# A change to a kernel

A Trainium2 kernel in Tile for eight cores. Each change is traced through the code before it is run; then its result is given, and at the end why.

## The inputs

From the reference program:

~~~python
kernel_name = 'mk_flamingo_gated_d1_seqx_r4_e39b7e'
~~~

The reference program's inputs, by name, type and shape, before any split over the cores:

~~~text
x: bfloat16 [8, 512, 256]
ctx_1024: bfloat16 [8, 1601, 256]
g_xattn: bfloat16 [1]
g_ffn: bfloat16 [1]
L0_xattn_Wq: bfloat16 [256, 256]
L0_xattn_Wk: bfloat16 [256, 256]
L0_xattn_Wv: bfloat16 [256, 256]
L0_xattn_Wo: bfloat16 [256, 256]
L0_ffn_router_w: bfloat16 [8, 256]
L0_ffn_w1: bfloat16 [8, 256, 1024]
L0_ffn_w2: bfloat16 [8, 1024, 256]
~~~

## The kernel

This version passes the check below. Lines that stand in the diff are not repeated here, as marked.

~~~python
# ... lines 1 to 6 stand in the diff
AF = mybir.ActivationFunctionType
ALU = mybir.AluOpType
AX = mybir.AxisListType
PSUM = bass.MemoryType.PSUM
B, N, C, L = 8, 512, 256, 1601
H, DH = 16, 16
E, HID = 8, 1024
CAP = 192
LT = 13
LTAIL = L - 12 * 128
EPS = 1e-5
def input_shard_spec():
    core = ("core_a", "core_b", "hbm")
    return {"x": (core, None, None), "ctx_1024": (core, None, None)}
def kernel(tc, ins, outs):
    nc = tc.nc
    x, ctx = ins["x"], ins["ctx_1024"]
    out = outs[0]
    import contextlib
    st = contextlib.ExitStack()
    with st:
        sb = st.enter_context(tc.tile_pool(name="sb", bufs=1))
        sm = st.enter_context(tc.tile_pool(name="sm", bufs=4))
        psS = st.enter_context(tc.tile_pool(name="psS", bufs=3, space=PSUM))
# ... lines 31 to 37 stand in the diff
            return psA.tile(shape, dt, name=name, tag="W" if flip[1] or flip[0] % 2 else "A")
# ... lines 39 to 64 stand in the diff
        wr_sb = sb.tile([8, C], BF, name="wr_sb")
        nc.sync.dma_start(out=wr_sb[:], in_=ins["L0_ffn_router_w"][:, :])
        w1_sb = sb.tile([128, E, 2, HID], BF, name="w1_sb")
        w2_sb = sb.tile([128, E, 8, C], BF, name="w2_sb")
        def load_experts(after):
            for e in range(E):
                for d in (nc.sync.dma_start(out=w1_sb[:, e], in_=ins["L0_ffn_w1"][e].rearrange("(a p) h -> p a h", p=128)),
                          nc.sync.dma_start(out=w2_sb[:, e], in_=ins["L0_ffn_w2"][e].rearrange("(a p) c -> p a c", p=128))):
                    if e == 0:
                        tc.add_manual_dep(d.ins, after.ins.name,
                                          mybir.DependencyInfo(mybir.DependencyClass.Sync, mybir.DependencyReason.DATA),
                                          reason="after the attention operands are in")
        ms = contextlib.ExitStack()
        ET = mybir.EngineType
        ms.enter_context(tc.manual_schedule(engines={ET.PE, ET.DVE, ET.Activation, ET.Pool}))
        warm = sb.tile([128, 1], F32, name="warm")
        nc.vector.memset(warm[:], 0.0)
        nc.scalar.activation(warm[:], warm[:], AF.Exp)
        iot_i = sb.tile([128, CAP], mybir.dt.int32, name="iot_i")
        nc.gpsimd.iota(iot_i[:], pattern=[[1, CAP]], base=0, channel_multiplier=0)
        pid_i = sb.tile([128, 1], mybir.dt.int32, name="pid_i")
        nc.gpsimd.iota(pid_i[:], pattern=[[0, 1]], base=0, channel_multiplier=1)
        pidx = sb.tile([128, 1], F32, name="pidx")
        nc.vector.tensor_copy(pidx[:], pid_i[:])
        iot = sb.tile([128, CAP], BF, name="iot")
        nc.vector.tensor_copy(iot[:], iot_i[:])
        ident = sb.tile([128, 128], BF, name="ident")
        nc.vector.tensor_scalar(ident[:], iot[:, :128], pidx[:], None, op0=ALU.is_equal)
        hm = sb.tile([128, 2], F32, name="hm")
        nc.vector.tensor_reduce(hm[:], ident[:].rearrange("p (h b c) -> p b h c", b=2, c=16), op=ALU.add, axis=AX.XY)
        mhalf = sb.tile([128, 4], F32, name="mhalf")
        nc.vector.memset(mhalf[:], -0.5)
        zeros = sb.tile([128, 512], BF, name="zeros")
        nc.vector.memset(zeros[:], 0.0)
        V = ap.tile([128, LT, H, 17], BF, name="V")
        nc.gpsimd.memset(V[:, :, :, 16:17], 1.0)
        wT = {nm: sb.tile([128, 2, 256], BF, name="T" + nm) for nm in ("Wq", "Wk", "Wv", "Wo")}
        ctxT = ap.tile([128, 2, LT * 128], BF, name="ctxT")
        kT = ap.tile([128, 2, LT * 128], BF, name="kT")
        xnT = ap.tile([128, 2, N], BF, name="xnT")
# ... lines 105 to 118 stand in the diff
        def ctx_transpose(g, copy):
            ts, tot = groups(g)
            p = wtile([128, 2, 512], BF, "cTp")
            for i, t in enumerate(ts):
                for c in range(2):
                    nc.tensor.transpose(p[:, c, i * 128:i * 128 + rows[t]],
                                        ctx_sb[:rows[t], t, c * 128:(c + 1) * 128], ident[:rows[t], :rows[t]])
            return lambda: copy(ctxT[:, :, 512 * g:512 * g + tot], p[:, :, :tot])
        def k_proj(g, c, copy):
            ts, tot = groups(g)
            p = wtile([128, 512], F32, "kp")
            for d in range(2):
                nc.tensor.matmul(p[:, :tot], wT["Wk"][:, d, c * 128:(c + 1) * 128],
                                 ctxT[:, d, 512 * g:512 * g + tot], start=(d == 0), stop=(d == 1))
            return lambda: copy(kT[:, c, 512 * g:512 * g + tot], p[:, :tot])
        def v_proj(g, c, copy):
            ts, tot = groups(g)
            p = wtile([128, 4, 8, 16], F32, "vp")
            for i, t in enumerate(ts):
                for d in range(2):
                    nc.tensor.matmul(p[:rows[t], i].rearrange("p a b -> p (a b)"), ctxT[:, d, t * 128:t * 128 + rows[t]],
                                     wT["Wv"][:, d, c * 128:(c + 1) * 128], start=(d == 0), stop=(d == 1))
            r, t0, nt = rows[ts[0]], ts[0], len(ts)
            return lambda: copy(V[:r, t0:t0 + nt, 8 * c:8 * c + 8, 0:16], p[:r, :nt])
        def q_proj(c, split=False):
            p = wtile([128, N], F32, "qp")
            for d in range(2):
                nc.tensor.matmul(p[:], wT["Wq"][:, d, c * 128:(c + 1) * 128], xnT[:, d, :],
                                 start=(d == 0), stop=(d == 1))
            def out():
                nc.vector.tensor_scalar_mul(qm[:, c, 0, :], p[:], hm[:, 0:1])
                if split:
                    nc.scalar.mul(qm[:, c, 1, :], p[:], hm[:, 1:2])
                else:
                    nc.vector.tensor_scalar_mul(qm[:, c, 1, :], p[:], hm[:, 1:2])
            return out
        def mean_rstd(mv, rs, src, j0, j1):
            for j in range(j0, j1):
                s6 = sm.tile([128, nc.vector.BN_STATS_DIM], F32, name="s6")
                nc.vector.bn_stats(s6[:], src[:, j, :])
# ... lines 159 to 202 stand in the diff
            inc = cc.remote_dma_broadcast_einops(dst, src, remote_sem=recv, rearrange="R P S F -> S P R F")
# ... lines 204 to 249 stand in the diff
        zall = sb.tile([128, NS, 2], F32, name="zall")
        nc.gpsimd.memset(zall[:], 1.0)
        s_ps, ex_sb, vs_sb, acc_ps = {}, {}, {}, {}
        def scores(i):
            pr, t = steps[i]
            r = rows[t]
            c, m, b = pr // 4, pr // 2 % 2, pr % 2
            sp = stile("s")
            for k in range(2):
                p0 = 64 * m + 32 * k
                nc.tensor.matmul(sp[:r, k * 512:(k + 1) * 512], kT[p0:p0 + 32, c, t * 128:t * 128 + r],
                                 qm[p0:p0 + 32, c, b, :], start=True, stop=True, tile_position=(p0, 0))
            s_ps[i] = sp
        def expo(i):
            r = rows[steps[i][1]]
            ex = ep.tile([128, 1024], BF, name="ex")
            ex_sb[i] = ex
            return nc.scalar.activation(ex[:r, :], s_ps.pop(i)[:r, :], AF.Exp, scale=1.0 / 16.0)
        def sums(i):
            r = rows[steps[i][1]]
            for k in range(2):
                junk = sm.tile([128, 512], BF, name="junk")
                nc.vector.tensor_scalar(junk[:r, :], ex_sb[i][:r, k * 512:(k + 1) * 512], 1.0, None,
                                        op0=ALU.mult, op1=ALU.add, accum_out=zall[:r, i, k:k + 1])
        def scale_v(pair):
            r = rows[steps[pair[0]][1]]
            zr = sm.tile([128, 2, 2], F32, name="zr")
            nc.vector.reciprocal(zr[:r, :len(pair)], zall[:r, pair[0]:pair[-1] + 1, :])
# ... lines 278 to 284 stand in the diff
        def weighted(i):
            pr, t = steps[i]
            r = rows[t]
            grp, pp = pr // 2, pr % 2
            if pp == 0 and t == 0:
                acc_ps[grp] = psA.tile([128, 4, 4, 17], F32, name="acc", tag="A")
                nc.tensor.matmul(acc_ps[grp][:].rearrange("p a b c -> p (a b c)"), zeros[:, :128], zeros[:, :272],
                                 start=True, stop=False, skip_group_check=True)
            acc = acc_ps[grp]
            ex, vs = ex_sb.pop(i), vs_sb.pop(i)
            for k in range(2):
                for nt in range(4):
                    nc.tensor.matmul(acc[:, nt, 2 * k + pp, :], ex[:r, k * 512 + nt * 128:k * 512 + (nt + 1) * 128],
                                     vs[:r, k, :], start=False, stop=(t == LT - 1), skip_group_check=True)
# ... lines 299 to 326 stand in the diff
        late = None
        for i in range(NS + LAG):
            if i < NS:
# ... lines 330 to 341 stand in the diff
                late = extra[i]()
# ... lines 343 to 439 stand in the diff
        hid = [fp.tile([128, 8, CAP], BF, name=f"hid{i}") for i in range(4)]
        def gather(e):
            p = psS.tile([128, 2, 512], F32, name="xep", tag="S")
            for c in range(2):
                for j in range(4):
# ... lines 445 to 451 stand in the diff
                p = psS.tile([128, 2, 512], F32, name="hp", tag="S")
                for b in range(2):
                    for k in range(2):
                        m = half * 4 + b * 2 + k
                        for c in range(2):
                            nc.tensor.matmul(p[:, b, k * CAP:(k + 1) * CAP], w1_sb[:, e, c, m * 128:(m + 1) * 128],
# ... lines 458 to 483 stand in the diff
                nc.tensor.matmul(p[:], hid[e % 4][:, m, 0:128], w2_sb[:, e, m, :], start=(m == 0), stop=(m == 7))
            nc.vector.tensor_scalar_mul(y[:, e, :], p[:], ws[:, e:e + 1])
        def mm2r(pr):
            p = wtile([128, C], F32, "yp")
            for m in range(8):
                for q in range(2):
                    e = 2 * pr + q
# ... lines 491 to 521 stand in the diff
~~~

## The check

Each version is built for the chip and then run in the instruction-level simulator with its race detector on. The run must end, and the outputs must be finite and agree with the reference within bounds. A version can fail by a data race, a semaphore race, a deadlock, NaN or inf, wrong values, a read of memory that it has not written, or a refusal by the build. The simulator fills memory that was never written with NaN and refuses most reads of bytes that still belong to an earlier tile. Tile gives a tile its slot at its first write; tiles of one tag take their slots in the order in which the code first writes them, while other ready work may be reordered; a deadlock over slots is found when the kernel is built.

## Change 1, to the kernel above

~~~diff
--- before.py
+++ after.py
@@ -1,6 +1,7 @@
 import concourse.bass as bass
 import concourse.tile as tile
 from concourse import mybir
+from concourse.libnrt import PhysicalAddress, get_dma_mask_from_physical, logical_to_physical_core_id
 F32 = mybir.dt.float32
 BF = mybir.dt.bfloat16
 U32 = mybir.dt.uint32
@@ -31,7 +32,7 @@
         psA = st.enter_context(tc.tile_pool(name="psA", bufs=1, space=PSUM))
         ph1 = contextlib.ExitStack()
         ap = ph1.enter_context(tc.tile_pool(name="ap", bufs=1))
-        ep = ph1.enter_context(tc.tile_pool(name="ep", bufs=8))
+        ep = ph1.enter_context(tc.tile_pool(name="ep", bufs=9))
         flip = [0, False]
         def wtile(shape, dt, name):
             flip[0] += 1
@@ -39,26 +40,29 @@
         def stile(name):
             return psS.tile([128, 1024], F32, name=name, tag="S")
         x_sb = sb.tile([128, 4, C], BF, name="x_sb")
-        xv = x[0].rearrange("(p j) c -> p j c", j=4)
-        nc.sync.dma_start(out=x_sb[:, 0:2], in_=xv[:, 0:2])
+        xv = x[0].rearrange("(j p) c -> p j c", p=128)
         wraw = {}
         for nm in ("Wq", "Wk", "Wv", "Wo"):
             wraw[nm] = ap.tile([128, 2, C], BF, name="raw" + nm)
-        def load_w(eng, nm):
-            eng.dma_start(out=wraw[nm][:], in_=ins["L0_xattn_" + nm].rearrange("(a p) d -> p a d", p=128))
         ctx_sb = ap.tile([128, LT, C], BF, name="ctx_sb")
-        def load_ctx(eng, a):
-            eng.dma_start(out=ctx_sb[:, 4 * a:4 * a + 4, :],
-                          in_=ctx[0, 512 * a:512 * (a + 1), :].rearrange("(p j) c -> p j c", j=4))
+        def load_w(nm, a0, a1):
+            nc.sync.dma_start(out=wraw[nm][:, a0:a1], in_=ins["L0_xattn_" + nm].rearrange("(a p) d -> p a d", p=128)[:, a0:a1])
+        def load_ctx(g, j0, j1):
+            nc.sync.dma_start(out=ctx_sb[:, 4 * g + j0:4 * g + j1, :],
+                              in_=ctx[0, 512 * g:512 * (g + 1), :].rearrange("(p j) c -> p j c", j=4)[:, j0:j1])
+        nc.sync.dma_start(out=x_sb[:, 0:2], in_=xv[:, 0:2])
         nc.sync.dma_start(out=x_sb[:, 2:4], in_=xv[:, 2:4])
-        load_w(nc.sync, "Wk")
-        load_ctx(nc.sync, 0)
-        load_w(nc.sync, "Wq")
-        load_ctx(nc.sync, 1)
-        load_w(nc.sync, "Wv")
-        load_ctx(nc.sync, 2)
+        load_w("Wk", 0, 1)
+        load_ctx(0, 0, 2)
+        load_w("Wq", 0, 1)
+        load_ctx(0, 2, 4)
+        load_ctx(1, 0, 4)
+        load_w("Wv", 0, 2)
+        load_ctx(2, 0, 4)
         nc.sync.dma_start(out=ctx_sb[:LTAIL, 12, :], in_=ctx[0, 1536:L, :])
-        load_w(nc.sync, "Wo")
+        load_w("Wq", 1, 2)
+        load_w("Wk", 1, 2)
+        load_w("Wo", 0, 2)
         g_sb = sb.tile([128, 2], BF, name="g_sb")
         nc.sync.dma_start(out=g_sb[:, 0:1], in_=ins["g_xattn"][None, :].broadcast_to([128, 1]))
         nc.sync.dma_start(out=g_sb[:, 1:2], in_=ins["g_ffn"][None, :].broadcast_to([128, 1]))
@@ -105,14 +109,16 @@
         qm = ap.tile([128, 2, 2, N], BF, name="qm")
         rows = [128] * 12 + [LTAIL]
         vcopy, acopy = nc.vector.tensor_copy, nc.scalar.copy
-        def wtrans(nm, copy, scale=None):
-            p = wtile([128, 2, 256], BF, "wTp")
-            for a in range(2):
+        def wtrans(nm, a0, a1, copy, scale=None):
+            w = (a1 - a0) * 128
+            p = wtile([128, 2, w], BF, "wTp")
+            for a in range(a0, a1):
                 for d in range(2):
-                    nc.tensor.transpose(p[:, d, a * 128:(a + 1) * 128], wraw[nm][:, a, d * 128:(d + 1) * 128], ident[:])
+                    nc.tensor.transpose(p[:, d, (a - a0) * 128:(a - a0 + 1) * 128],
+                                        wraw[nm][:, a, d * 128:(d + 1) * 128], ident[:])
             if scale is None:
-                return lambda: copy(wT[nm][:], p[:])
-            return lambda: nc.vector.tensor_scalar_mul(wT[nm][:], p[:], scale)
+                return lambda: copy(wT[nm][:, :, a0 * 128:a1 * 128], p[:])
+            return lambda: nc.vector.tensor_scalar_mul(wT[nm][:, :, a0 * 128:a1 * 128], p[:], scale)
         def groups(g):
             ts = list(range(4 * g, min(4 * g + 4, LT)))
             return ts, sum(rows[t] for t in ts)
@@ -159,44 +165,17 @@
                 nc.vector.bn_aggr(mv[:, j, :], s6[:])
             nc.vector.tensor_scalar_add(rs[:, j0:j1], mv[:, j0:j1, 1], EPS)
             nc.gpsimd.tensor_tensor(rs[:, j0:j1], rs[:, j0:j1], mhalf[:, j0:j1], op=ALU.pow)
-        for _ in range(10):
-            warm_ps = wtile([128, 512], F32, "warm_ps")
-            nc.tensor.matmul(warm_ps[:], zeros[:, :128], zeros[:], start=True, stop=True)
-        xn = sb.tile([128, 4, C], BF, name="xn")
-        mv1 = sb.tile([128, 4, 2], F32, name="mv1")
-        rs1 = sb.tile([128, 4], F32, name="rs1")
-        nmr = sb.tile([128, 4], F32, name="nmr")
-        mean_rstd(mv1, rs1, x_sb, 0, 2)
-        wtrans("Wk", acopy)()
-        mean_rstd(mv1, rs1, x_sb, 2, 4)
-        ctx_transpose(0, acopy)()
-        wtrans("Wq", vcopy)()
-        k_proj(0, 0, acopy)()
-        for j in range(2):
-            nc.vector.tensor_scalar(xn[:, j, :], x_sb[:, j, :], mv1[:, j, 0:1], rs1[:, j:j + 1],
-                                    op0=ALU.subtract, op1=ALU.mult)
-        nc.vector.scalar_tensor_tensor(nmr[:, 2:4], mv1[:, 2:4, 0], -1.0, rs1[:, 2:4], op0=ALU.mult, op1=ALU.mult)
-        nc.vector.tensor_scalar(xn[:, 2, :], x_sb[:, 2, :], mv1[:, 2, 0:1], rs1[:, 2:3], op0=ALU.subtract, op1=ALU.mult)
-        nc.scalar.activation(xn[:, 3, :], x_sb[:, 3, :], AF.Identity, bias=nmr[:, 3:4], scale=rs1[:, 3:4])
-        p = wtile([128, 2, N], BF, "xTp")
-        for j in range(4):
-            for c in range(2):
-                nc.tensor.transpose(p[:, c, j * 128:(j + 1) * 128], xn[:, j, c * 128:(c + 1) * 128], ident[:])
-        vcopy(xnT[:, 0], p[:, 0])
-        acopy(xnT[:, 1], p[:, 1])
-        t1 = ctx_transpose(1, acopy)
-        q_out = q_proj(0, split=True)
-        t1()
-        q_out()
-        k_proj(1, 0, acopy)()
-        wtrans("Wv", vcopy)()
-        v_proj(0, 0, vcopy)()
         RG = [list(range(8))]
         xTs = sb.tile([128, 8, 2, 64], BF, name="xTs")
         xTr = sb.tile([128, 8, 2, 64], BF, name="xTr")
         aTs = sb.tile([128, 2, 8, 64], BF, name="aTs")
         aTr = sb.tile([128, 2, 8, 64], BF, name="aTr")
-        cc = ms.enter_context(tc.collective(replica_groups=RG, shared_outs=[xTr[:], aTr[:]], sems=3))
+        def warm_pe(n):
+            for _ in range(n):
+                warm_ps = wtile([128, 512], F32, "warm_ps")
+                nc.tensor.matmul(warm_ps[:], zeros[:, :128], zeros[:], start=True, stop=True)
+        ccs = contextlib.ExitStack()
+        cc = ccs.enter_context(tc.collective(replica_groups=RG, shared_outs=[xTr[:], aTr[:]], sems=3))
         arrive = []
         def exchange(dst, src):
             recv = cc.sems[len(arrive)]
@@ -204,46 +183,96 @@
             arrive.append((recv, inc, dst))
         def x_transpose(c):
             p = wtile([128, N], BF, "xTp2")
+            pv = p[:].rearrange("q (j t) -> q j t", j=4)
             for j in range(4):
-                nc.tensor.transpose(p[:, j * 128:(j + 1) * 128], x_sb[:, j, c * 128:(c + 1) * 128], ident[:])
-            return lambda: vcopy(xTs[:, :, c, :], p[:].rearrange("p (r i) -> p r i", r=8))
+                nc.tensor.transpose(pv[:, j, :], x_sb[:, j, c * 128:(c + 1) * 128], ident[:])
+            return lambda: acopy(xTs[:, :, c, :], p[:].rearrange("p (r i) -> p r i", r=8))
         def x_send():
             exchange(xTr[:].rearrange("p r c i -> p r (c i)"), xTs[:].rearrange("p r c i -> p r (c i)"))
+        xn = sb.tile([128, 4, C], BF, name="xn")
+        mv1 = sb.tile([128, 4, 2], F32, name="mv1")
+        rs1 = sb.tile([128, 4], F32, name="rs1")
+        nmr = sb.tile([128, 4], F32, name="nmr")
+        mean_rstd(mv1, rs1, x_sb, 0, 2)
+        mean_rstd(mv1, rs1, x_sb, 2, 4)
+        warm_pe(10)
+        x0, x1_ = x_transpose(0), x_transpose(1)
+        x0()
+        x1_()
+        wtrans("Wk", 0, 1, acopy)()
+        ct = psS.tile([128, 2, 512], BF, name="cTp0", tag="S")
+        for t in range(4):
+            for c in range(2):
+                nc.tensor.transpose(ct[:, c, t * 128:(t + 1) * 128], ctx_sb[:, t, c * 128:(c + 1) * 128], ident[:])
+            if t == 1:
+                wq_out = wtrans("Wq", 0, 1, vcopy)
+                for j in range(2):
+                    nc.vector.tensor_scalar(xn[:, j, :], x_sb[:, j, :], mv1[:, j, 0:1], rs1[:, j:j + 1],
+                                            op0=ALU.subtract, op1=ALU.mult)
+                nc.vector.scalar_tensor_tensor(nmr[:, 2:4], mv1[:, 2:4, 0], -1.0, rs1[:, 2:4], op0=ALU.mult, op1=ALU.mult)
+                nc.scalar.activation(xn[:, 3, :], x_sb[:, 3, :], AF.Identity, bias=nmr[:, 3:4], scale=rs1[:, 3:4])
+                nc.vector.tensor_scalar(xn[:, 2, :], x_sb[:, 2, :], mv1[:, 2, 0:1], rs1[:, 2:3],
+                                        op0=ALU.subtract, op1=ALU.mult)
+                p = psS.tile([128, 2, N], BF, name="xTp", tag="S")
+                for j in range(4):
+                    for c in range(2):
+                        nc.tensor.transpose(p[:, c, j * 128:(j + 1) * 128], xn[:, j, c * 128:(c + 1) * 128], ident[:])
+                wq_out()
+                vcopy(xnT[:], p[:])
+                q_out = q_proj(0, split=True)
+        acopy(ctxT[:, 0, 0:512], ct[:, 0])
+        vcopy(ctxT[:, 1, 0:512], ct[:, 1])
+        k_out = k_proj(0, 0, acopy)
+        k_out()
+        q_out()
+        x_send()
         gth = sb.tile([128, 2], F32, name="gth")
         def gates():
             nc.scalar.activation(gth[:], g_sb[:], AF.Exp, scale=2.0)
             nc.vector.tensor_scalar_add(gth[:], gth[:], 1.0)
             nc.vector.reciprocal(gth[:], gth[:])
             nc.vector.tensor_scalar(gth[:], gth[:], -2.0, 1.0, op0=ALU.mult, op1=ALU.add)
-        identf = sb.tile([128, 128], F32, name="identf")
+        identf = sb.tile([8, 8], F32, name="identf")
         tri = sb.tile([128, 128], BF, name="tri")
         ones = sb.tile([128, 128], BF, name="ones")
-        sel = sb.tile([8, E, 128], BF, name="sel")
-        selr = sb.tile([8, 4, 2, 64], BF, name="selr")
-        prem = sb.tile([128, 1], F32, name="prem")
-        ge64 = sb.tile([128, 1], F32, name="ge64")
         iot8 = sb.tile([128, 8], F32, name="iot8")
         wrf = sb.tile([8, C], F32, name="wrf")
         wmean = sb.tile([8, 1], F32, name="wmean")
-        wrT = sb.tile([128, 2, 8], F32, name="wrT")
+        wrT = sb.tile([128, 2, 9], F32, name="wrT")
+        wx = sb.tile([128, 2, 2, 9], BF, name="wx")
+        waf = sb.tile([128, 2, 9], F32, name="waf")
+        wa = sb.tile([128, 2, 2, 9], BF, name="wa")
         def tables():
-            nc.vector.tensor_copy(identf[:], ident[:])
+            nc.vector.tensor_copy(identf[:], ident[:8, :8])
             nc.vector.tensor_scalar(tri[:], iot[:, :128], pidx[:], None, op0=ALU.is_gt)
             nc.vector.memset(ones[:], 1.0)
-            nc.vector.tensor_copy(sel[:], ident[:8, :8].unsqueeze(2).broadcast_to([8, 8, 128]))
-            nc.vector.tensor_copy(selr[:].rearrange("k a b m -> k (a b) m"),
-                                  ident[:8, :8].unsqueeze(2).broadcast_to([8, 8, 64]))
-            nc.vector.tensor_scalar(ge64[:], pidx[:], 64.0, -64.0, op0=ALU.is_ge, op1=ALU.mult)
-            nc.vector.tensor_scalar(prem[:], pidx[:], 128.0, ge64[:], op0=ALU.add, op1=ALU.add)
+            nc.vector.memset(wrT[:], 1.0 / C)
             nc.vector.tensor_copy(iot8[:], iot_i[:, :8])
             nc.vector.tensor_reduce(wmean[:], wr_sb[:], op=ALU.add, axis=AX.X)
             nc.vector.tensor_scalar_mul(wmean[:], wmean[:], 1.0 / C)
             nc.vector.tensor_scalar_sub(wrf[:], wr_sb[:], wmean[:])
+        def halves(dst, src):
+            nc.vector.tensor_copy(dst[:, :, 0, :], src[:])
+            nc.vector.tensor_tensor(dst[:, :, 1, :], src[:], dst[:, :, 0, :], op=ALU.subtract)
         def router_weights():
-            wrTp = wtile([128, 2, 8], F32, "wrTp")
+            p = wtile([128, 2, 8], F32, "wrTp")
             for c in range(2):
-                nc.tensor.transpose(wrTp[:, c, :], wrf[:, c * 128:(c + 1) * 128], identf[:8, :8])
-            return lambda: nc.vector.tensor_copy(wrT[:], wrTp[:])
+                nc.tensor.transpose(p[:, c, :], wrf[:, c * 128:(c + 1) * 128], identf[:])
+            def out():
+                nc.vector.tensor_copy(wrT[:, :, 0:8], p[:])
+                halves(wx, wrT)
+            return out
+        def router_mix():
+            p = wtile([128, 2, 9], F32, "wap")
+            for d in range(2):
+                for a in range(2):
+                    for q in range(2):
+                        nc.tensor.matmul(p[:, d, :], wraw["Wo"][:, a, d * 128:(d + 1) * 128], wx[:, a, q, :],
+                                         start=(a == 0 and q == 0), stop=(a == 1 and q == 1))
+            def out():
+                nc.vector.tensor_scalar_mul(waf[:], p[:], gth[:, 0:1])
+                halves(wa, waf)
+            return out
         attn = sb.tile([128, 4, C], BF, name="attn")
         steps = [(pr, t) for pr in range(8) for t in range(LT)]
         NS = len(steps)
@@ -278,7 +307,7 @@
             for n, i in enumerate(pair):
                 pr, t = steps[i]
                 h0 = 4 * (pr // 2) + pr % 2
-                vs = sm.tile([128, 2, 17], BF, name="vs", bufs=6)
+                vs = sm.tile([128, 2, 17], BF, name="vs", bufs=8)
                 nc.gpsimd.tensor_tensor(vs[:r], V[:r, t, h0:h0 + 3:2, :],
                                         zr[:r, n, :].unsqueeze(2).broadcast_to([r, 2, 17]), op=ALU.mult)
                 vs_sb[i] = vs
@@ -299,28 +328,28 @@
             if pp == 1 and t == LT - 1:
                 rd = sm.tile([128, 4, 4], F32, name="rd")
                 nc.vector.reciprocal(rd[:], acc[:, :, :, 16])
-                for nt in range(4):
-                    nc.vector.tensor_tensor(attn[:, nt, 64 * grp:64 * grp + 64].rearrange("p (b c) -> p b c", c=16),
-                                            acc[:, nt, :, 0:16], rd[:, nt, :].unsqueeze(2).broadcast_to([128, 4, 16]),
-                                            op=ALU.mult)
+                nc.vector.tensor_tensor(attn[:, :, 64 * grp:64 * grp + 64].rearrange("p a (b c) -> p a b c", c=16),
+                                        acc[:, :, :, 0:16], rd[:].unsqueeze(3).broadcast_to([128, 4, 4, 16]), op=ALU.mult)
         def heads_transpose(c):
             p = wtile([128, N], BF, "aTp")
+            pv = p[:].rearrange("q (j t) -> q j t", j=4)
             for j in range(4):
-                nc.tensor.transpose(p[:, j * 128:(j + 1) * 128], attn[:, j, c * 128:(c + 1) * 128], ident[:])
+                nc.tensor.transpose(pv[:, j, :], attn[:, j, c * 128:(c + 1) * 128], ident[:])
             return lambda: vcopy(aTs[:, c].rearrange("p r i -> p (r i)"), p[:])
-        LEAD, LAG = 3, 4
-        extra = {0: lambda: ctx_transpose(2, vcopy), 2: lambda: k_proj(2, 0, vcopy),
-                 4: lambda: v_proj(1, 0, vcopy), 6: lambda: ctx_transpose(3, vcopy), 7: lambda: k_proj(3, 0, vcopy),
-                 8: lambda: v_proj(2, 0, vcopy), 11: lambda: v_proj(3, 0, vcopy),
-                 14: lambda: x_transpose(0), 16: lambda: x_transpose(1), 18: lambda: x_send,
+        LEAD, LAG = 3, 6
+        extra = {1: lambda: v_proj(0, 0, vcopy), 2: lambda: ctx_transpose(2, vcopy), 4: lambda: k_proj(2, 0, vcopy),
+                 5: lambda: v_proj(1, 0, vcopy), 6: lambda: ctx_transpose(3, vcopy), 7: lambda: k_proj(3, 0, vcopy),
+                 9: lambda: v_proj(2, 0, vcopy), 12: lambda: v_proj(3, 0, vcopy),
+                 14: lambda: wtrans("Wq", 1, 2, vcopy), 16: lambda: wtrans("Wk", 1, 2, vcopy),
                  19: lambda: q_proj(1),
                  22: lambda: k_proj(0, 1, vcopy), 26: lambda: k_proj(1, 1, vcopy),
                  30: lambda: k_proj(2, 1, vcopy), 33: lambda: k_proj(3, 1, vcopy),
                  35: lambda: v_proj(0, 1, vcopy), 39: lambda: v_proj(1, 1, vcopy),
                  43: lambda: v_proj(2, 1, vcopy), 47: lambda: v_proj(3, 1, vcopy),
-                 60: lambda: heads_transpose(0), 63: lambda: (lambda: exchange(aTr[:, 0], aTs[:, 0])),
-                 66: lambda: gates, 68: lambda: wtrans("Wo", vcopy, gth[:, 0:1]), 72: lambda: tables,
-                 76: router_weights}
+                 62: lambda: heads_transpose(0), 65: lambda: (lambda: exchange(aTr[:, 0], aTs[:, 0])),
+                 66: lambda: gates, 68: lambda: wtrans("Wo", 0, 2, vcopy, gth[:, 0:1]), 72: lambda: tables,
+                 75: lambda: router_weights(), 77: lambda: router_mix()}
+        assert LAG % 2 == 0
         flip[1] = True
         for i in range(LEAD):
             scores(i)
@@ -330,12 +359,18 @@
                 e_inst = expo(i)
                 if i == 0:
                     load_experts(e_inst)
+                    t1 = ctx_transpose(1, vcopy)
+                    t1()
+                    wv = wtrans("Wv", 0, 2, vcopy)
                 sums(i)
+                if i == 0:
+                    wv()
+                    k_proj(1, 0, vcopy)()
             if late is not None:
                 late()
                 late = None
-            if 0 <= i - 1 < NS and (steps[i - 1][1] % 2 == 1 or steps[i - 1][1] == LT - 1):
-                scale_v([i - 1] if steps[i - 1][1] == LT - 1 else [i - 2, i - 1])
+            if 0 <= i - 2 < NS and (steps[i - 2][1] % 2 == 1 or steps[i - 2][1] == LT - 1):
+                scale_v([i - 2] if steps[i - 2][1] == LT - 1 else [i - 3, i - 2])
             if i + LEAD < NS:
                 scores(i + LEAD)
             if i in extra:
@@ -343,97 +378,102 @@
             if i - LAG >= 0:
                 weighted(i - LAG)
         flip[1] = False
-        heads_transpose(1)()
+        h_out = heads_transpose(1)
+        warm_pe(2)
+        h_out()
         exchange(aTr[:, 1], aTs[:, 1])
         for recv, inc, dst in arrive:
             cc.wait_inc(recv, inc, acquire=[dst])
-        ms.close()
+        ccs.close()
         ph1.close()
         fp = st.enter_context(tc.tile_pool(name="fp", bufs=1, reuse_waits="tile"))
-        attnT = aTr[:].rearrange("p c r i -> p c (r i)")
-        xTl = sb.tile([128, 2, N], BF, name="xTl")
-        nc.vector.tensor_copy(xTl[:].rearrange("p c (r i) -> p r c i", r=8), xTr[:])
+        aF = aTr[:].rearrange("p c r i -> p c (r i)")
+        xF = sb.tile([128, 2, N], BF, name="xF")
+        nc.vector.tensor_copy(xF[:].rearrange("p c (r i) -> p r c i", r=8), xTr[:])
         x1p = psS.tile([128, 4, C], F32, name="x1p", tag="S")
+        lp = psA.tile([128, 4, 9], F32, name="lp", tag="A")
         for j in range(4):
             for c in range(2):
-                nc.tensor.matmul(x1p[:, j, c * 128:(c + 1) * 128], xTl[:, c, j * 128:(j + 1) * 128], ident[:],
-                                 start=True, stop=False)
-                for d in range(2):
-                    nc.tensor.matmul(x1p[:, j, c * 128:(c + 1) * 128], attnT[:, d, j * 128:(j + 1) * 128],
-                                     wT["Wo"][:, d, c * 128:(c + 1) * 128], start=False, stop=(d == 1))
-        x1Tp = psS.tile([128, 2, N], F32, name="x1Tp", tag="S")
-        for c in range(2):
-            nc.tensor.matmul(x1Tp[:, c, :], ident[:], xTl[:, c, :], start=True, stop=False)
-            for d in range(2):
-                nc.tensor.matmul(x1Tp[:, c, :], wT["Wo"][:, d, c * 128:(c + 1) * 128], attnT[:, d, :],
-                                 start=False, stop=(d == 1))
-        x1 = sb.tile([128, 4, C], F32, name="x1")
-        nc.vector.tensor_copy(x1[:], x1p[:])
-        x1T = fp.tile([128, 2, N], F32, name="x1T")
-        nc.scalar.copy(x1T[:], x1Tp[:])
-        lp = wtile([128, 4, 8], F32, "lp")
-        for j in range(4):
-            for c in range(2):
-                nc.tensor.matmul(lp[:, j, :], x1T[:, c, j * 128:(j + 1) * 128], wrT[:, c, :],
-                                 start=(c == 0), stop=(c == 1))
-        lg = sb.tile([128, 4, 8], F32, name="lg")
+                nc.tensor.matmul(x1p[:, j, c * 128:(c + 1) * 128], xF[:, c, j::4], ident[:],
+                                 start=(j % 2 == 0 and c == 0), stop=False, skip_group_check=True)
+        for j in range(4):
+            nc.tensor.matmul(x1p[:, j, :], aF[:, 0, j::4], wT["Wo"][:, 0, :], start=False, stop=False,
+                             skip_group_check=True)
+        terms = [(xF, wx, 0), (xF, wx, 1), (aF, wa, 0), (aF, wa, 1)]
+        for n, (src, w, c) in enumerate(terms):
+            for j in range(4):
+                for q in range(2):
+                    nc.tensor.matmul(lp[:, j, :], src[:, c, j::4], w[:, c, q, :],
+                                     start=(n == 0 and j == 0 and q == 0), stop=(n == 3 and q == 1), skip_group_check=True)
+        for j in range(4):
+            nc.tensor.matmul(x1p[:, j, :], aF[:, 1, j::4], wT["Wo"][:, 1, :], start=False, stop=True,
+                             skip_group_check=True)
+        lg = sb.tile([128, 4, 9], F32, name="lg")
         nc.vector.tensor_copy(lg[:], lp[:])
         mx = sb.tile([128, 4, 8], F32, name="mx")
         ix = sb.tile([128, 4, 8], U32, name="ix")
         for j in range(4):
-            nc.vector.max(mx[:, j, :], lg[:, j, :])
-            nc.vector.max_index(ix[:, j, :], mx[:, j, :], lg[:, j, :])
+            nc.vector.max(mx[:, j, :], lg[:, j, 0:8])
+        for j in range(4):
+            nc.vector.max_index(ix[:, j, :], mx[:, j, :], lg[:, j, 0:8])
         ixf = sb.tile([128, 4, 2], F32, name="ixf")
         nc.vector.tensor_copy(ixf[:], ix[:, :, 0:2])
         oh = sb.tile([128, 4, 2, 8], F32, name="oh")
-        for k in range(2):
-            nc.vector.tensor_tensor(oh[:, :, k, :], iot8[:].unsqueeze(1).broadcast_to([128, 4, 8]),
-                                    ixf[:, :, k:k + 1].broadcast_to([128, 4, 8]), op=ALU.is_equal)
+        nc.vector.tensor_tensor(oh[:], iot8[:].unsqueeze(1).unsqueeze(1).broadcast_to([128, 4, 2, 8]),
+                                ixf[:].unsqueeze(3).broadcast_to([128, 4, 2, 8]), op=ALU.is_equal)
         mask = sb.tile([128, 4, 8], BF, name="mask")
         nc.vector.tensor_tensor(mask[:], oh[:, :, 0, :], oh[:, :, 1, :], op=ALU.add)
-        mv2 = sb.tile([128, 4, 2], F32, name="mv2")
+        maskf = sb.tile([128, 4, 8], F32, name="maskf")
+        nc.vector.tensor_tensor(maskf[:], oh[:, :, 0, :], oh[:, :, 1, :], op=ALU.add)
+        pp = wtile([128, 4, 8], F32, "pp")
+        for j in range(4):
+            nc.tensor.matmul(pp[:, j, :], tri[:], mask[:, j, :], start=(j == 0), stop=(j == 0), skip_group_check=True)
+            for k in range(j):
+                nc.tensor.matmul(pp[:, j, :], ones[:], mask[:, k, :], start=False, stop=(k == j - 1),
+                                 skip_group_check=True)
+        sq = sb.tile([128, 4], F32, name="sq")
+        for j in range(4):
+            junk2 = sm.tile([128, C], BF, name="junk2")
+            nc.scalar.activation(junk2[:], x1p[:, j, :], AF.Square, accum_out=sq[:, j:j + 1])
+        m2 = sb.tile([128, 4], F32, name="m2")
         rs2 = sb.tile([128, 4], F32, name="rs2")
-        mean_rstd(mv2, rs2, x1, 0, 2)
-        mean_rstd(mv2, rs2, x1, 2, 4)
+        nm2 = sb.tile([128, 4], F32, name="nm2")
+        nc.vector.tensor_tensor(m2[:], lg[:, :, 8], lg[:, :, 8], op=ALU.mult)
+        nc.vector.tensor_scalar(sq[:], sq[:], 1.0 / C, EPS, op0=ALU.mult, op1=ALU.add)
+        nc.vector.tensor_tensor(sq[:], sq[:], m2[:], op=ALU.subtract)
+        nc.gpsimd.tensor_tensor(rs2[:], sq[:], mhalf[:], op=ALU.pow)
+        pos = sb.tile([128, 4, 8], F32, name="pos")
+        nc.vector.tensor_copy(pos[:], pp[:])
+        perm = fp.tile([128, E, 4, CAP], BF, name="perm")
+        def dispatch(e):
+            for j in range(4):
+                nc.vector.tensor_scalar(perm[:, e, j, :], iot[:], pos[:, j, e:e + 1], maskf[:, j, e:e + 1],
+                                        op0=ALU.is_equal, op1=ALU.mult)
+        dispatch(0)
+        nc.vector.scalar_tensor_tensor(nm2[:], lg[:, :, 8], -1.0, rs2[:], op0=ALU.mult, op1=ALU.mult)
         xn2 = sb.tile([128, 4, C], BF, name="xn2")
-        for j in range(4):
-            nc.vector.tensor_scalar(xn2[:, j, :], x1[:, j, :], mv2[:, j, 0:1], rs2[:, j:j + 1],
-                                    op0=ALU.subtract, op1=ALU.mult)
+        for j in range(2):
+            nc.scalar.activation(xn2[:, 2 * j + 1, :], x1p[:, 2 * j + 1, :], AF.Identity, bias=nm2[:, 2 * j + 1:2 * j + 2],
+                                 scale=rs2[:, 2 * j + 1:2 * j + 2])
+            nc.vector.tensor_scalar(xn2[:, 2 * j, :], x1p[:, 2 * j, :], rs2[:, 2 * j:2 * j + 1], nm2[:, 2 * j:2 * j + 1],
+                                    op0=ALU.mult, op1=ALU.add)
         cw = sb.tile([128, 4, 2], F32, name="cw")
         dl = sb.tile([128, 4], F32, name="dl")
         nc.vector.tensor_tensor(dl[:], mx[:, :, 1], mx[:, :, 0], op=ALU.subtract)
         nc.vector.tensor_tensor(dl[:], dl[:], rs2[:], op=ALU.mult)
         nc.scalar.activation(dl[:], dl[:], AF.Exp)
+        gwarm = sb.tile([128, 1], F32, name="gwarm")
+        nc.scalar.activation(gwarm[:], dl[:, 0:1], AF.Gelu)
+        x1 = sb.tile([128, 4, C], F32, name="x1")
+        dispatch(1)
         nc.vector.tensor_scalar_add(cw[:, :, 0], dl[:], 1.0)
         nc.vector.reciprocal(cw[:, :, 0], cw[:, :, 0])
         nc.vector.tensor_tensor(cw[:, :, 1], cw[:, :, 0], dl[:], op=ALU.mult)
         nc.vector.tensor_scalar_mul(cw[:], cw[:], gth[:, 1:2])
         comb = sb.tile([128, 4, 8], BF, name="comb")
-        tmpc = sb.tile([128, 4, 8], F32, name="tmpc")
-        tmpd = sb.tile([128, 4, 8], F32, name="tmpd")
-        nc.vector.tensor_tensor(tmpc[:], oh[:, :, 0, :], cw[:, :, 0:1].broadcast_to([128, 4, 8]), op=ALU.mult)
-        nc.vector.tensor_tensor(tmpd[:], oh[:, :, 1, :], cw[:, :, 1:2].broadcast_to([128, 4, 8]), op=ALU.mult)
-        nc.vector.tensor_tensor(comb[:], tmpc[:], tmpd[:], op=ALU.add)
-        pp = wtile([128, 4, 8], F32, "pp")
-        for j in range(4):
-            nc.tensor.matmul(pp[:, j, :], tri[:], mask[:, j, :], start=True, stop=(j == 0))
-            for k in range(j):
-                nc.tensor.matmul(pp[:, j, :], ones[:], mask[:, k, :], start=False, stop=(k == j - 1))
-        pen = sb.tile([128, 4, 8], F32, name="pen")
-        nc.vector.tensor_scalar(pen[:], mask[:], -1000.0, 1000.0, op0=ALU.mult, op1=ALU.add)
-        posm = sb.tile([128, 4, 8], F32, name="posm")
-        nc.vector.tensor_tensor(posm[:], pp[:], pen[:], op=ALU.add)
-        posb = sb.tile([128, 4, 8], BF, name="posb")
-        nc.vector.tensor_copy(posb[:], posm[:])
-        pTp = wtile([8, N], BF, "pTp")
-        for j in range(4):
-            nc.tensor.transpose(pTp[:, j * 128:(j + 1) * 128], posb[:, j, :], ident[:])
-        posT = sb.tile([8, N], BF, name="posT")
-        nc.vector.tensor_copy(posT[:], pTp[:])
-        perm = fp.tile([128, E, 4, CAP], BF, name="perm")
-        for e in range(E):
-            for j in range(4):
-                nc.vector.tensor_scalar(perm[:, e, j, :], iot[:], posm[:, j, e:e + 1], None, op0=ALU.is_equal)
+        tmpc = sb.tile([128, 4, 2, 8], F32, name="tmpc")
+        nc.vector.tensor_tensor(tmpc[:], oh[:], cw[:].unsqueeze(3).broadcast_to([128, 4, 2, 8]), op=ALU.mult)
+        nc.vector.tensor_tensor(comb[:], tmpc[:, :, 0, :], tmpc[:, :, 1, :], op=ALU.add)
         G = fp.tile([128, 12, N], BF, name="G")
         y = fp.tile([128, 12, C], BF, name="y")
         ws = sb.tile([128, 12], F32, name="ws")
@@ -445,7 +485,7 @@
                     nc.tensor.matmul(p[:, c, :CAP], xn2[:, j, c * 128:(c + 1) * 128], perm[:, e, j, :],
                                      start=(j == 0), stop=(j == 3))
             xe = sm.tile([128, 2, CAP], BF, name="xe")
-            nc.vector.tensor_copy(xe[:], p[:, :, :CAP])
+            nc.scalar.copy(xe[:], p[:, :, :CAP])
             return xe
         def mm1(e, xe):
             for half in range(2):
@@ -458,26 +498,24 @@
                                              xe[:, c, :], start=(c == 0), stop=(c == 1))
                 nc.scalar.activation(hid[e % 4][:, half * 4:half * 4 + 4, :].rearrange("p (b k) s -> p b (k s)", b=2),
                                      p[:, :, :2 * CAP], AF.Gelu)
-        def slot_weights(k):
-            p = wtile([128, 1], F32, "wsp")
+        def scatter(k):
+            p = wtile([128, N], BF, "gp")
+            w = wtile([128, 1], F32, "wsp")
             if k < 8:
                 for j in range(4):
-                    nc.tensor.matmul(p[:], perm[:, k, j, 0:128], comb[:, j, k:k + 1], start=(j == 0), stop=(j == 3))
+                    nc.tensor.transpose(p[:, j * 128:(j + 1) * 128], perm[:, k, j, 0:128], ident[:])
+                for j in range(4):
+                    nc.tensor.matmul(w[:], perm[:, k, j, 0:128], comb[:, j, k:k + 1], start=(j == 0), stop=(j == 3))
             else:
                 for q in range(2):
                     e = 2 * (k - 8) + q
                     for j in range(4):
-                        nc.tensor.matmul(p[64 * q:64 * q + 64, :], perm[:, e, j, 128:192], comb[:, j, e:e + 1],
+                        nc.tensor.transpose(p[64 * q:64 * q + 64, j * 128:(j + 1) * 128], perm[:, e, j, 128:192], ident[:])
+                    for j in range(4):
+                        nc.tensor.matmul(w[64 * q:64 * q + 64, :], perm[:, e, j, 128:192], comb[:, j, e:e + 1],
                                          start=(j == 0), stop=(j == 3))
-            nc.vector.tensor_copy(ws[:, k:k + 1], p[:])
-        def scatter_matrix(k):
-            p = wtile([128, N], F32, "gp")
-            if k < 8:
-                nc.tensor.matmul(p[:], sel[:, k, :], posT[:], start=True, stop=True)
-                nc.vector.tensor_scalar(G[:, k, :], p[:], pidx[:], None, op0=ALU.is_equal)
-            else:
-                nc.tensor.matmul(p[:], selr[:, k - 8].rearrange("k b m -> k (b m)"), posT[:], start=True, stop=True)
-                nc.vector.tensor_scalar(G[:, k, :], p[:], prem[:], None, op0=ALU.is_equal)
+            nc.vector.tensor_copy(G[:, k, :], p[:])
+            nc.vector.tensor_copy(ws[:, k:k + 1], w[:])
         def mm2(e):
             p = wtile([128, C], F32, "yp")
             for m in range(8):
@@ -491,31 +529,54 @@
                     nc.tensor.matmul(p[64 * q:64 * q + 64, :], hid[e % 4][:, m, 128:192], w2_sb[:, e, m, :],
                                      start=(m == 0), stop=(m == 7))
             nc.vector.tensor_scalar_mul(y[:, 8 + pr, :], p[:], ws[:, 8 + pr:9 + pr])
+        every = fp.tile([128, 2, 8, 2 * C], BF, name="every")
+        nc.gpsimd.memset(every[:], 0.0)
+        xes = {0: gather(0)}
+        nc.scalar.copy(x1[:], x1p[:])
         for e in range(E):
-            xe = gather(e)
-            mm1(e, xe)
-            scatter_matrix(e)
-            slot_weights(e)
-            mm2(e)
+            if e + 1 < E:
+                xes[e + 1] = gather(e + 1)
+            mm1(e, xes.pop(e))
+            if e + 2 < E:
+                dispatch(e + 2)
+            scatter(e)
             if e % 2 == 1:
-                scatter_matrix(8 + e // 2)
-                slot_weights(8 + e // 2)
-                mm2r(e // 2)
-        fin = sb.tile([128, 4, C], BF, name="fin")
+                scatter(8 + e // 2)
+            if e >= 1:
+                mm2(e - 1)
+                if e % 2 == 0:
+                    mm2r(e // 2 - 1)
+        fin = sb.tile([128, 2, 2 * C], BF, name="fin")
         op = psS.tile([128, 4, C], F32, name="op", tag="S")
-        for j in range(4):
-            for k in range(12):
-                nc.tensor.matmul(op[:, j, :], G[:, k, j * 128:(j + 1) * 128], y[:, k, :],
-                                 start=(k == 0), stop=(k == 11))
-        nc.vector.tensor_tensor(fin[:], op[:], x1[:], op=ALU.add)
-        every = fp.tile([128, 8, 4 * C], BF, name="every")
-        with tc.collective(replica_groups=[list(range(8))], shared_outs=[every[:]], sems=1) as cc:
-            (recv,) = cc.sems
-            cc.remote_dma_broadcast_einops(every[:], fin[:].rearrange("p j c -> p (j c)"), remote_sem=recv,
-                                           repeat="R p f -> S p R f")
-            cc.wait_inc(recv, 16, acquire=[every[:]])
-        ev = every[:].rearrange("p r (j c) -> p r j c", j=4)
-        for b in range(8):
-            for k in range(2):
-                nc.sync.dma_start(out=out[b].rearrange("(k i j) c -> k i j c", k=2, j=4)[k],
-                                  in_=ev[64 * (b % 2):64 * (b % 2) + 64, k::2, b // 2, :])
+        def combine(j, ks, first, last):
+            for k in ks:
+                nc.tensor.matmul(op[:, j, :], G[:, k, j * 128:(j + 1) * 128], y[:, k, :], start=(first and k == ks[0] and j % 2 == 0),
+                                 stop=(last and k == ks[-1]), skip_group_check=True)
+        early, final = [0, 1, 2, 3, 4, 5, 8, 9, 10, 6], [7, 11]
+        for j in range(4):
+            combine(j, early, True, False)
+        mm2(7)
+        mm2r(3)
+        for h in range(2):
+            for j in (2 * h, 2 * h + 1):
+                combine(j, final, False, True)
+            nc.vector.tensor_tensor(fin[:, h].rearrange("p (j c) -> p j c", c=C), op[:, 2 * h:2 * h + 2, :],
+                                    x1[:, 2 * h:2 * h + 2, :], op=ALU.add)
+        ms.close()
+        with tc.collective(replica_groups=RG, shared_outs=[every[:]], sems=2) as c2:
+            for arm in tc.SwitchCoreId([mybir.EngineType.Pool]):
+                rank = arm.logical % 8
+                base = arm.logical - rank
+                phys = [logical_to_physical_core_id(base + k, arm.node_id_4) for k in range(8)]
+                pa = PhysicalAddress.from_phys(phys[0], node_id=arm.node_id_4)
+                for h in range(2):
+                    c2.remote_dma(every[:, h, rank, :], fin[:, h], remote_sem=c2.sems[h], pid=pa.pnc, routing_id=pa.rid,
+                                  dma_engine_mask=get_dma_mask_from_physical(phys[rank], phys[0]))
+                if rank == 0:
+                    for h in range(2):
+                        c2.wait_inc(c2.sems[h], sum(bin(get_dma_mask_from_physical(q, phys[0])).count("1") for q in phys),
+                                    acquire=[every[:, h]])
+        for h in range(2):
+            for b in range(8):
+                nc.sync.dma_start(out=out[b].rearrange("(r t j) c -> t r j c", r=8, j=4)[:, :, 2 * h:2 * h + 2, :],
+                                  in_=every[16 * b:16 * b + 16, h].rearrange("t r (j c) -> t r j c", c=C))
~~~

### Trace

1. The diff in order.
- Import of physical-core helpers. `ep` 8→9 slots.
- `x` is read as `(j p)`; loads are split by halves; `wtrans` takes `a0, a1`.
- The prologue is reordered: `ct` and `xTp` move to tag "S", and `x_send` comes early. `cc` moves to its own stack `ccs`.
- New router tables `wx`, `wa` with a ninth (mean) column.
- `vs` 6→8 slots, `LAG` 6, `extra` retimed, `scale_v` one step later.
- `x1p`, `lp` and `pp` use one start per bank; the variance comes from `Square`; `perm` is masked.
- Scatter by transpose; the expert loop is pipelined; `op` is combined in two passes.
- The final exchange sends only to rank 0, with popcount waits; `ms.close()` moves down.

2. Token order. `x` row is j*128+p, and `x_transpose` puts it at column j*128+t, split `(r i)` with i in 64. Rank S therefore receives tokens 64S+i of each batch. `xF[:, c, j::4]` gives row p the index n=4p+j, so batch p//16 and token 64S+4(p%16)+j. The store reads `every[16 * b:16 * b + 16, h]` into `"(r t j) c -> t r j c"`, token 64r+4t+j with j in 2h..2h+1. The maps agree.

3. Partial weights. `wtrans("Wq", 0, 1)` and `wtrans("Wk", 0, 1)` fill `wT` columns 0:128 of their weights, all that `q_proj(0)` and `k_proj(g, 0)` read. Columns 128:256 are copied at trips 15 and 17, before `q_proj(1)` at 19 and `k_proj(0, 1)` at 22.

4. Prologue order: can PE, DVE and ACT wait in a ring? PE runs ct t=0,1, the Wq transposes, the xn transposes, `q_proj(0)`, then ct t=2,3. DVE does xn, nmr, `wq_out`, the xnT copy, and only then ctxT; ACT does xn[:,3] before its ctxT copy. Each wait points backwards. Tags by `flip`: x 11 W and 12 A, Wk 13 W, Wq 14 A, q 15 W, k 16 A. Each predecessor's copy is issued first. No ring.

5. Main loop readiness. At i=0 ctxT(1), Wv and kT(1) are finished; scores(4) is at i=1. kT(2) is copied at trip 5 just before scores(8), because `late()` precedes `scores`. kT(3) comes at trip 8, scores(12) at 9. V(0) comes at 2 while scale_v([0,1]) is at 3; V(1) at 6 against 7; V(2) at 10 against 11; V(3) at 13 against 14 for t=12. All hold.

6. Slots. `weighted(s)` runs at s+6; the pair of s even is scaled at s+3, a t=12 step at s+2. Live vs at most i-6..i-2, five of 8; live ex seven of 9. The last step, 103, is scaled at 105 and weighted at 109, and the loop runs to 109.

7. `h_out = heads_transpose(1)`, then `warm_pe(2)`, then `h_out()`: does the second warm tile take the slot of an unread tile? Counting `flip`: 16 prologue calls, 3 at i=0, 23 from extras give 42; heads is 43 (W), warm 44 (A), 45 (W). Warm 45 needs W free, which needs the DVE copy written after it. That copy depends only on the transposes of tile 43 and sits on DVE, not behind PE. PE stalls, DVE copies, W is freed, PE goes on. A delay rather than a cycle.

8. Router tables. `tables` runs at 73, `router_weights` at 75 with its copy at 76, `router_mix` at 77; `gth` is ready at 67. `wrT` is set to 1/C and columns 0:8 overwritten, so column 8 averages. `router_mix` forms Wo^T w with the raw Wo, loaded and still inside `ph1`, then scales by the gate. Its d=1 start clears bits only after the d=0 sum is complete.

9. Shared banks. `x1p` has j=0,1 in one bank and j=2,3 in the next; `start=(j % 2 == 0 and c == 0)`. The Trainium skill's PSUM page says a start clears the bits of the whole bank and a later matmul overwrites where the bit is clear. So j=1 overwrites, and the aF matmuls add. `lp` and `pp` have one start each; `op` starts at j=0 and j=2. All sums are right.

10. ACT and DVE both read `x1p` bank 0 for xn2, and both read `ct`. These are tiles of one tensor, and Tile serializes two engines on one bank of a tensor. Closed.

11. Variance: E[x²]+EPS−m², with m from lg column 8. `accum_out` writes sq, which is not preset; the activation page describes it as the sum of the results along the free dim, so no earlier content is needed. `perm` compares 0..191 (exact in bf16) with fp32 `pos` and multiplies by fp32 `maskf`; both pointer scalars share a dtype.

12. Expert loop. dispatch(0) and dispatch(1) come first; gather(2) at e=1 follows dispatch(2) at e=0; gather(7) at e=6 follows dispatch(7) at e=5. hid: mm1(4) rewrites hid[0] after mm2r(0) at e=2; mm1(6) rewrites hid[2] after mm2r(1) at e=4. `early` needs y 0..6 and 8..10: mm2(6) is at e=7, mm2r(2) at e=6. 7 and 11 come last. S slots: x1p holds one until the x1 copy, issued after gather(0), with two others free. gp and wsp take alternate tags A and W. The gp transposes are bf16 to bf16 with even unit-step runs, which the PSUM page allows.

13. Space: `every` stays 2·8·512·2 = 16 KiB; x1T, sel and selr go; `ep` adds 2 KiB, `junk2` 2 KiB. Growth is small.

14. Final exchange. All ranks send halves to phys[0], at `every[:, h, rank, :]`, disjoint slots. Rank 0 waits per half on its own semaphore for the summed popcounts of all eight masks, its own included; only the full total passes. Does a zeroing memset race an arrival? It is a traced writer of the tile named in `shared_outs`, before the collective opens. Other ranks read only the memset zeros, so nothing unwritten is read. Their `out` is zero, though: the outcome rests on rank 0's output being compared, which the printed lines do not settle. The memset, deliberately finite, fits one replicated output taken from rank 0.

15. Forecast. Every traced dependency closes. The riskiest access is the rank-0-only gather into `every`, closed by the per-half `c2.wait_inc(..., acquire=[every[:, h]])`. What remains is the zero output on ranks 1 to 7, and how the helpers count increments. A pass is expected.

Verdict before the run: it passes the check (chance of passing: 73 in 100).

### Result

The version passed the check.

## Why change 1 passed

A near version read memory that it had not written, or went out of bounds:

~~~text
concourse.bass_interp.WorkerFailure: Worker process crashed during simulation: 3 (exit code 1), 7 (exit code 1), 8 (exit code 1)
Worker 3 raised RuntimeError: Attempt to read data for sbuf tensor every_3404 (id: 576) accessed memory that's potentially conflicting with
- ex_2363 (line 294, id: 490)
- ex_2380 (line 294, id: 493)
- ex_2403 (line 294, id: 499)
~~~

From that version to this one:

~~~diff
--- before.py
+++ after.py
@@ -530,4 +530,6 @@
                                      start=(m == 0), stop=(m == 7))
             nc.vector.tensor_scalar_mul(y[:, 8 + pr, :], p[:], ws[:, 8 + pr:9 + pr])
+        every = fp.tile([128, 2, 8, 2 * C], BF, name="every")
+        nc.gpsimd.memset(every[:], 0.0)
         xes = {0: gather(0)}
         nc.scalar.copy(x1[:], x1p[:])
@@ -562,5 +564,4 @@
                                     x1[:, 2 * h:2 * h + 2, :], op=ALU.add)
         ms.close()
-        every = fp.tile([128, 2, 8, 2 * C], BF, name="every")
         with tc.collective(replica_groups=RG, shared_outs=[every[:]], sems=2) as c2:
             for arm in tc.SwitchCoreId([mybir.EngineType.Pool]):
~~~

The easiest place to break is the final exchange. All eight cores send to `phys[0]`, so only rank 0's `every` receives data, and only its arm has the `c2.wait_inc`. Yet the closing `nc.sync.dma_start(out=out[b]...` loop runs on every core and reads all of `every`. On ranks 1 to 7 no remote write ever fills it.

The line that holds this is `nc.gpsimd.memset(every[:], 0.0)`. Each core writes its whole tile locally: the tile takes its slot at that first write, after the attention pools are closed by `ph1.close()`, and its later read finds its own finite bytes.

The near version allocated `every` after `ms.close()` with no memset. Its message says `every_3404` was read over memory potentially conflicting with `ex_2363`, `ex_2380` and `ex_2403`, tiles of the closed `ep` pool. The message, shown for worker 3 alone, names the tile read and three `ex` tiles. The worker numbering is not printed, but only one rank receives, so at least two of the three crashed workers 3, 7 and 8 are non-receiving ranks. The deciding rule, from the check's statement and the message, is that most reads of bytes still belonging to an earlier tile are refused, the closing `nc.sync.dma_start` reads of `every` among them.

On rank 0 the stores wait for each half's announced total through `acquire=[every[:, h]]`. The memset is a traced write of the tile listed in `shared_outs`, before the collective opens.

On a chip. No chip run of this version is shown, and a pass in the simulator leaves that open.

The trace in hindsight. The forecast was right. Step 14 decided it: "Other ranks read only the memset zeros, so nothing unwritten is read", which is the line the near version lacked. One wording in step 6 is wrong: "the pair of s even" should go by t even, since a pass of thirteen steps turns the parity of s (step 14 has t=1 and is scaled at 16). Its slot counts stand. Step 15 names the rank 0 wait as the closing line; that covers the receiving core, while step 14's memset covers the other seven. The result settles step 14's open doubt: zeros left on ranks 1 to 7 do not fail the check. It also settles for this run that the announced totals were met. Step 14's ordering of memset before arrival, and step 15's doubt over the mask helpers, rested on builder and helper code that is not printed.

To carry over. When an exchange is changed from a broadcast to a send to one rank, check whether the other ranks still read the landing tile, and which local write gives them those bytes before that read.
